# A change to a kernel

A Trainium2 kernel in raw Bass. Each change is traced through the code before it is run; then its result is given, and at the end why.

## The inputs

From the reference program:

~~~python
kernel_name = 'mk_vit_tower_d1_tok_img1024_r4_0bef9e'
~~~

The reference program's inputs, by name, type and shape:

~~~text
x: float32 [4, 512, 256, 4]
L0_tok_weight: float32 [256, 4]
L0_tok_weighted_sum: float32 [256, 256]
L0_attn_W_in: float32 [256, 1024]
L0_attn_conv_w: float32 [512, 1, 4]
L0_attn_conv_b: float32 [512]
L0_attn_W_x: float32 [512, 96]
L0_attn_W_dt: float32 [64, 512]
L0_attn_b_dt: float32 [512]
L0_attn_A_log: float32 [512, 16]
L0_attn_Dp: float32 [512]
L0_attn_W_out: float32 [512, 256]
L0_ffn_W_router: float32 [256, 4]
L0_ffn_W1: float32 [4, 256, 1024]
L0_ffn_b1: float32 [4, 1024]
L0_ffn_Wo: float32 [1024, 256]
L0_ffn_bo: float32 [256]
L0_ffn_ln_gamma: float32 [256]
L0_ffn_ln_beta: float32 [256]
~~~

## The kernel

This version passes the check below. Parts that the changes do not touch are left out, as marked.

~~~python
import concourse.bass as bass
from concourse import mybir
from contextlib import ExitStack
P = 128
BATCH, SEQ = 4, 512
IN, TAPD, D = 256, 4, 256
KT = IN * TAPD // P
DC = D // P
LAYERS = 4
STEPS = LAYERS * BATCH
INNER, STATE, CONV, RANK = 512, 16, 4, 64
NI = INNER // P
TC = SEQ // P
EXPERTS, FF = 4, 1024
FC = FF // P
XPROJ = RANK + 2 * STATE
GROUP = 4
NG = STATE // GROUP
HALF = NI // 2
U_SS, U_WIN, U_WX, U_BT, U_WDT, U_DUT = 0, 1, 9, 10, 11, 15
P_USES = 19
U_BACK, U_WOUT = 0, NI
O_USES = NI + DC
def build(nc, x_t, ws_t, w_t, w_in, conv_w, conv_b, w_x, w_dt, b_dt, a_log, d_skip, w_out,
          w_router, w1, b1, wo, bo, gamma, beta, out):
    f32 = mybir.dt.float32
    ALU = mybir.AluOpType
    ACT = mybir.ActivationFunctionType
    h_dram = nc.dram_tensor("h_dram", (BATCH, P, DC, SEQ), f32, kind="Internal").ap()
    x_dram = nc.dram_tensor("x_dram", (STEPS + BATCH, P, DC, SEQ), f32, kind="Internal").ap()
    c_dram = nc.dram_tensor("c_dram", (STEPS, STATE, SEQ), f32, kind="Internal").ap()
    ctx = ExitStack()
    with ctx:
        def sem(name):
            return ctx.enter_context(nc.semaphore(name))
        def tensors(stack):
            def sb(name, shape):
                return stack.enter_context(nc.sbuf_tensor(name, shape, f32))
            def pb(name, shape):
                return stack.enter_context(nc.psum_tensor(name, shape, f32))
            return sb, pb
# ... lines 42 to 44 left out
        mean_w = sb("mean_w", [P, P])
        ident_ready = sem("ident_ready")
        ones_ready = sem("ones_ready")
        x_stored = sem("x_stored")
        h_stored = sem("h_stored")
        tok = ExitStack()
        with tok:
# ... lines 52 to 54 left out
            wc = sb("wc", [P, KT, D])
            xT = sb("xT", [P, 2, KT, SEQ])
            h = sb("h", [P, 2, DC, SEQ])
            xc = sb("xc", [P, DC, SEQ])
            sq = sb("sq", [P, DC, SEQ])
            rstd = sb("rstd", [P, SEQ])
            xo = sb("xo", [P, 2, DC, SEQ])
# ... lines 62 to 67 left out
            tok_done = sem("tok_done")
            h_ready = sem("h_ready")
            mean_done = sem("mean_done")
            xc_ready = sem("xc_ready")
            sq_ready = sem("sq_ready")
            var_done = sem("var_done")
            ve_ready = sem("ve_ready")
            std_ready = sem("std_ready")
            rstd_ready = sem("rstd_ready")
            xo_ready = sem("xo_ready")
            with nc.Block() as block:
                @block.sync
                def _(sp):
                    for d in range(TAPD):
                        sp.dma_start(ws[d::TAPD, :, :], ws_t.rearrange("(kc i) o -> i kc o", kc=KT))\
                            .then_inc(tw_in, 16)
                        sp.dma_start(wd[d::TAPD, :], w_t[d, :].partition_broadcast(P // TAPD))\
                            .then_inc(tw_in, 16)
                    for par in range(2):
                        sp.dma_start(xT[:, par, :, :], x_t[par]).then_inc(xT_in[par], 16)
                    for b in range(BATCH):
                        sp.wait_ge(h_ready, b + 1)
                        sp.dma_start(h_dram[b], h[:, b % 2, :, :]).then_inc(h_stored, 16)
                        if b + 2 < BATCH:
                            sp.dma_start(xT[:, b % 2, :, :], x_t[b + 2]).then_inc(xT_in[b % 2], 16)
                        sp.wait_ge(xo_ready, b + 1)
                        sp.dma_start(x_dram[b], xo[:, b % 2, :, :]).then_inc(x_stored, 16)
                    sp.wait_ge(x_stored, 16 * BATCH)
                    sp.wait_ge(h_stored, 16 * BATCH)
                @block.gpsimd
                def _(pool):
                    nc.gpsimd.memset(ident[:, :], 0.0).then_inc(ident_ready, 1)
                    pool.wait_ge(ident_ready, 1)
                    nc.gpsimd.affine_select(out=ident[:, :], in_=ident[:, :], compare_op=ALU.not_equal,
                                            fill=1.0, base=0, pattern=[[-1, P]], channel_multiplier=1)\
                        .then_inc(ident_ready, 1)
                    nc.gpsimd.memset(ones[:, :], 1.0).then_inc(ones_ready, 1)
                    nc.gpsimd.memset(mean_w[:, :], 1.0 / D).then_inc(ones_ready, 1)
                @block.tensor
                def _(pe):
                    pe.wait_ge(wc_ready, 1)
                    pe.wait_ge(ones_ready, 2)
                    with pe.Fori(0, BATCH // 2) as j:
                        for par in range(2):
                            pe.wait_ge(xT_in[par], 16 * j + 16)
                            for m in range(DC):
                                for kc in range(KT):
                                    last = nc.tensor.matmul(tok_ps[:, par, m, :], wc[:, kc, m * P:(m + 1) * P],
                                                            xT[:, par, kc, :], start=kc == 0, stop=kc == KT - 1)
                            last.then_inc(tok_done, 1)
                            pe.wait_ge(h_ready, 2 * j + par + 1)
                            for m in range(DC):
                                last = nc.tensor.matmul(mean_ps[:, :], mean_w[:, :], h[:, par, m, :],
                                                        start=m == 0, stop=m == DC - 1)
                            last.then_inc(mean_done, 1)
                            pe.wait_ge(sq_ready, 2 * j + par + 1)
                            for m in range(DC):
                                last = nc.tensor.matmul(var_ps[:, :], mean_w[:, :], sq[:, m, :],
                                                        start=m == 0, stop=m == DC - 1)
                            last.then_inc(var_done, 1)
                @block.scalar
                def _(act):
                    with act.Fori(0, BATCH // 2) as j:
                        for par in range(2):
                            act.wait_ge(xc_ready, 2 * j + par + 1)
                            nc.scalar.activation(sq[:, :, :], xc[:, :, :], ACT.Square).then_inc(sq_ready, 1)
                            act.wait_ge(ve_ready, 2 * j + par + 1)
                            nc.scalar.activation(rstd[:, :], rstd[:, :], ACT.Sqrt).then_inc(std_ready, 1)
                @block.vector
                def _(dve):
                    dve.wait_ge(tw_in, 2 * TAPD * 16)
                    nc.vector.tensor_tensor(wc[:, :, :], ws[:, :, :], wd[:, :].unsqueeze(1).broadcast_to([P, KT, D]),
                                            ALU.mult).then_inc(wc_ready, 1)
                    with dve.Fori(0, BATCH // 2) as j:
                        for par in range(2):
                            n = 2 * j + par + 1
                            dve.wait_ge(tok_done, n)
                            dve.wait_ge(h_stored, 16 * (2 * j + par))
                            nc.vector.tensor_copy(h[:, par, :, :], tok_ps[:, par, :, :]).then_inc(h_ready, 1)
                            dve.wait_ge(mean_done, n)
                            nc.vector.tensor_tensor(xc[:, :, :], h[:, par, :, :],
                                                    mean_ps[:, :].unsqueeze(1).broadcast_to([P, DC, SEQ]),
                                                    ALU.subtract).then_inc(xc_ready, 1)
                            dve.wait_ge(var_done, n)
                            dve.wait_ge(xo_ready, n - 1)
                            nc.vector.tensor_scalar(rstd[:, :], var_ps[:, :], 1e-5, None, ALU.add)\
                                .then_inc(ve_ready, 1)
                            dve.wait_ge(std_ready, n)
                            nc.vector.reciprocal(rstd[:, :], rstd[:, :]).then_inc(rstd_ready, 1)
                            dve.wait_ge(rstd_ready, n)
                            dve.wait_ge(x_stored, 16 * (2 * j + par))
                            nc.vector.tensor_tensor(xo[:, par, :, :], xc[:, :, :],
                                                    rstd[:, :].unsqueeze(1).broadcast_to([P, DC, SEQ]),
                                                    ALU.mult).then_inc(xo_ready, 1)
        tok.close()
        mam = ExitStack()
        with mam:
            sb, pb = tensors(mam)
            w_in_sb = sb("w_in_sb", [P, DC, 2 * INNER])
            w_x_sb = sb("w_x_sb", [P, NI, XPROJ])
            w_dt_sb = sb("w_dt_sb", [RANK, INNER])
            w_out_sb = sb("w_out_sb", [P, NI, D])
            conv_w_sb = sb("conv_w_sb", [P, NI, CONV])
            vec_sb = sb("vec_sb", [P, 3, NI])
            neg_a = sb("neg_a", [P, NI, STATE])
            xt = sb("xt", [P, DC, SEQ])
# ... lines 174 to 199 left out
            o_full = sem("o_full")
# ... lines 201 to 231 left out
            def steps(eng, scan_step):
                scan_step(0, 0, True, False)
                with eng.Fori(0, (STEPS - 2) // 2) as j:
                    scan_step(2 * j + 1, 1, False, False)
                    scan_step(2 * j + 2, 0, False, False)
                scan_step(STEPS - 1, 1, False, True)
            with nc.Block() as block:
                @block.sync
                def _(sp):
                    sp.dma_start(w_in_sb[:, :, :], w_in.rearrange("(c p) n -> p c n", p=P)).then_inc(weights_in, 16)
                    sp.dma_start(w_x_sb[:, :, :], w_x.rearrange("(c p) n -> p c n", p=P)).then_inc(weights_in, 16)
                    sp.dma_start(w_dt_sb[:, :], w_dt).then_inc(weights_in, 16)
                    sp.dma_start(w_out_sb[:, :, :], w_out.rearrange("(c p) n -> p c n", p=P)).then_inc(weights_in, 16)
                    sp.dma_start(conv_w_sb[:, :, :], conv_w.rearrange("(c p) a n -> p c (a n)", p=P)).then_inc(weights_in, 16)
                    sp.dma_start(vec_sb[:, 0, :], conv_b).then_inc(weights_in, 16)
                    sp.dma_start(vec_sb[:, 1, :], b_dt).then_inc(weights_in, 16)
                    sp.dma_start(vec_sb[:, 2, :], d_skip).then_inc(weights_in, 16)
                    sp.dma_start(neg_a[:, :, :], a_log.rearrange("(c p) n -> p c n", p=P)).then_inc(weights_in, 16)
                    sp.dma_start(xt[:, :, :], x_dram[0]).then_inc(x_loaded, 16)
                    sp.wait_ge(dbl_ready, 1)
                    sp.dma_start(c_dram[0], dbl[RANK + STATE:, :]).then_inc(c_stored, 16)
                    sp.wait_ge(c_stored, 16)
                    sp.dma_start(c_rep[:, 0, :, :], c_dram[0, 0:GROUP].partition_broadcast(P)).then_inc(c_in[0], 16)
                    def scan_step(k, q, first, last):
                        def value(v):
                            return v if first or last else sp.snap(v)
                        kp, ks, slot = value(k + 1), value(k + 0), value(k + BATCH - 1)
                        used = [value(2 * STATE * k + 2 * GROUP * g) for g in range(NG)]
                        x_there, xt_read = value(16 * k + 32), value(k + 1)
                        x_made, dbl_made = value(DC * k), value(k + 2)
                        def spread(step, g, groups_used):
                            if not (first and groups_used == 0):
                                sp.wait_ge(hc_ready, used[groups_used])
                            sp.dma_start(c_rep[:, g % 2, :, :],
                                         c_dram[step, g * GROUP:(g + 1) * GROUP].partition_broadcast(P))\
                                .then_inc(c_in[g % 2], 16)
                        if not last:
                            sp.wait_ge(xn_ready, xt_read)
                            sp.wait_ge(x_stored, x_there)
                            sp.dma_start(xt[:, :, :], x_dram[kp]).then_inc(x_loaded, 16)
                        spread(ks, 1, 0)
                        spread(ks, 2, 1)
                        spread(ks, 3, 2)
                        if not first:
                            sp.wait_ge(x_out_ready, x_made)
                            sp.dma_start(x_dram[slot], x_out[:, :, :]).then_inc(x_stored, 16)
                        if not last:
                            sp.wait_ge(dbl_ready, dbl_made)
                            sp.dma_start(c_dram[kp], dbl[RANK + STATE:, :]).then_inc(c_stored, 16)
                            sp.wait_ge(hc_ready, used[NG - 1])
                            sp.wait_ge(c_stored, x_there)
                            sp.dma_start(c_rep[:, 0, :, :], c_dram[kp, 0:GROUP].partition_broadcast(P))\
                                .then_inc(c_in[0], 16)
                    steps(sp, scan_step)
                    sp.wait_ge(x_out_ready, DC * STEPS)
                    sp.dma_start(x_dram[STEPS + BATCH - 1], x_out[:, :, :]).then_inc(x_stored, 16)
                @block.gpsimd
                def _(pool):
                    nc.gpsimd.memset(x_in[:, :, 0:CONV - 1], 0.0).then_inc(setup, 1)
                    def scan_step(k, q, first, last):
                        for s in range(STATE):
                            g = s // GROUP
                            if s % GROUP == 0:
                                pool.wait_ge(c_in[g % 2], 16 * (2 * k + g // 2 + 1))
                            for half in range(2):
                                pool.wait_ge(scanned, NI * (STATE * k + s) + HALF * (half + 1))
                                part = hid[:, s % 2, half * HALF:(half + 1) * HALF, :]
                                nc.gpsimd.tensor_tensor(part, part, c_rep[:, g % 2, s % GROUP, :].unsqueeze(1)
                                                        .broadcast_to([P, HALF, SEQ]), ALU.mult).then_inc(hc_ready, 1)
                    steps(pool, scan_step)
                @block.scalar
                def _(act):
                    act.wait_ge(weights_in, 9 * 16)
                    nc.scalar.activation(neg_a[:, :, :], neg_a[:, :, :], ACT.Exp).then_inc(a_exp, 1)
                    def project(s, kp, q, first):
                        if s == 5:
                            act.wait_ge(ss_ready, kp + 1)
                            nc.scalar.activation(norm[:, :], norm[:, :], ACT.Sqrt).then_inc(norm_ready, 1)
                        if s in (7, 8):
                            for m in (2 * (s - 7), 2 * (s - 7) + 1):
# ... lines 312 to 342 left out
                        if s == 15:
                            for tc in range(TC):
                                n = U_DUT + tc
                                act.wait_ge(p_full, P_USES * kp + n + 1)
                                nc.scalar.activation(du_t[:, q, tc, :], shared[n % 2][:, :], ACT.Copy)\
                                    .then_inc(du_t_ready, 1)
                    def output(s, ko):
                        if s == 4:
                            for m in range(DC):
                                n = U_WOUT + m
                                act.wait_ge(o_full, O_USES * ko + n + 1)
                                act.wait_ge(x_stored, 16 * (ko + BATCH))
                                nc.scalar.activation(x_out[:, m, :], shared[n % 2][:, :], ACT.Copy)\
                                    .then_inc(x_out_ready, 1)
                    for s in range(STATE):
                        project(s, 0, 0, True)
                    def scan_step(k, q, first, last):
                        for s in range(STATE):
                            if s == 0:
# ... lines 362 to 383 left out
                def _(dve):
                    dve.wait_ge(a_exp, 1)
                    nc.vector.tensor_scalar(neg_a[:, :, :], neg_a[:, :, :], -1.0, None, ALU.mult).then_inc(setup, 1)
                    nc.vector.tensor_scalar(conv_w_sb[:, :, :], conv_w_sb[:, :, :], 0.5, None, ALU.mult).then_inc(setup, 1)
                    nc.vector.tensor_scalar(vec_sb[:, 0, :], vec_sb[:, 0, :], 0.5, None, ALU.mult).then_inc(setup, 1)
                    nc.vector.tensor_scalar(w_out_sb[:, :, :], w_out_sb[:, :, :], 0.5, None, ALU.mult).then_inc(setup, 1)
                    dve.wait_ge(setup, 5)
                    def project(s, kp, q, first):
                        if s == 2:
                            dve.wait_ge(x_loaded, 16 * (kp + 1))
                            if not first:
                                dve.wait_ge(p_full, P_USES * kp - (P_USES - U_WX))
                            nc.vector.tensor_tensor(xn[:, :, :], xt[:, :, :], xt[:, :, :], ALU.mult).then_inc(squares, 1)
                        if s == 3:
                            dve.wait_ge(p_full, P_USES * kp + U_SS + 1)
# ... lines 399 to 402 left out
                        if s == 5:
                            dve.wait_ge(norm_ready, kp + 1)
                            nc.vector.reciprocal(norm[:, :], norm[:, :]).then_inc(rnorm_ready, 1)
                            dve.wait_ge(rnorm_ready, kp + 1)
                            nc.vector.scalar_tensor_tensor(xn[:, :, :], xt[:, :, :], float(D) ** 0.5,
                                                           norm[:, :].unsqueeze(1).broadcast_to([P, DC, SEQ]),
                                                           ALU.mult, ALU.mult).then_inc(xn_ready, 1)
                        if s in (7, 8):
                            for d in (2 * (s - 7), 2 * (s - 7) + 1):
                                dve.wait_ge(x_in_ready, NI * kp + d + 1)
                                nc.vector.tensor_scalar(u[:, q, d, :], x_in[:, d, CONV - 1:],
                                                        conv_w_sb[:, d, CONV - 1:CONV], vec_sb[:, 0, d:d + 1],
                                                        ALU.mult, ALU.add).then_inc(conv_step, 1)
                                for t in range(1, CONV):
                                    tap = CONV - 1 - t
                                    dve.wait_ge(conv_step, CONV * (NI * kp + d) + t)
                                    nc.vector.scalar_tensor_tensor(u[:, q, d, :], x_in[:, d, tap:tap + SEQ],
                                                                   conv_w_sb[:, d, tap:tap + 1], u[:, q, d, :],
                                                                   ALU.mult, ALU.add).then_inc(conv_step, 1)
                        if s in (9, 10):
                            for m in (2 * (s - 9), 2 * (s - 9) + 1):
# ... lines 424 to 428 left out
                        if s == 9:
                            for d in range(NI):
                                dve.wait_ge(tanh_u_ready, NI * kp + d + 1)
                                nc.vector.scalar_tensor_tensor(u[:, q, d, :], tmp[:, d, :], 1.0, u[:, q, d, :],
                                                               ALU.add, ALU.mult).then_inc(u_ready, 1)
                        if s == 11:
                            n = U_BT
# ... lines 436 to 438 left out
                        if s in (11, 12):
                            for d in ((0,) if s == 11 else range(1, NI)):
                                n = U_WDT + d
                                dve.wait_ge(p_full, P_USES * kp + n + 1)
                                nc.vector.tensor_scalar(delta[:, q, d, :], shared[n % 2][:, :], vec_sb[:, 1, d:d + 1],
                                                        None, ALU.add).then_inc(v_ready, 1)
                        if s == 12:
                            dve.wait_ge(v_ready, NI * (kp + 1))
                            dve.wait_ge(u_ready, NI * (kp + 1))
                            nc.vector.scalar_tensor_tensor(tmp[:, :, :], delta[:, q, :, :], -1.0, delta[:, q, :, :],
                                                           ALU.mult, ALU.min)\
                                .then_inc(abs_ready, 1)
                        if s == 13:
                            dve.wait_ge(log_ready, kp + 1)
                            nc.vector.scalar_tensor_tensor(delta[:, q, :, :], delta[:, q, :, :], 0.0, tmp[:, :, :],
                                                           ALU.max, ALU.add).then_inc(delta_ready, 1)
                            dve.wait_ge(delta_ready, kp + 1)
                            nc.vector.tensor_tensor(tmp[:, :, :], delta[:, q, :, :], u[:, q, :, :], ALU.mult)\
                                .then_inc(du_ready, 1)
                    def output(s, ko, q):
                        if s == 1:
                            for d in range(NI):
                                dve.wait_ge(summed, 2 * STATE * (ko + 1))
                                dve.wait_ge(o_full, O_USES * ko)
                                nc.vector.tensor_copy(y_sb[:, d, :], y_ps[d][:, :]).then_inc(y_out, 1)
                        if s == 2:
                            for d in range(NI):
                                n = U_BACK + d
                                dve.wait_ge(o_full, O_USES * ko + n + 1)
                                nc.vector.scalar_tensor_tensor(y_sb[:, d, :], u[:, q, d, :], vec_sb[:, 2, d:d + 1],
                                                               shared[n % 2][:, :], ALU.mult, ALU.add)\
                                    .then_inc(skip_ready, 1)
                                dve.wait_ge(skip_ready, NI * ko + d + 1)
                                nc.vector.tensor_tensor(y_sb[:, d, :], y_sb[:, d, :], gate[:, q, d, :], ALU.mult)\
                                    .then_inc(gated, 1)
                    for s in range(STATE):
                        project(s, 0, 0, True)
                    def scan_step(k, q, first, last):
                        for s in range(STATE):
                            i = STATE * k + s
# ... lines 479 to 494 left out
                def _(pe):
                    pe.wait_ge(setup, 5)
                    pe.wait_ge(weights_in, 9 * 16)
                    def turned(dst, src):
                        for c in range(len(src)):
                            last = nc.tensor.transpose(dst[:, c * P:(c + 1) * P], src[c], ident[:, :])
                        return last
                    def project(s, kp, bank_free):
# ... lines 503 to 541 left out
                        if s in (11, 12):
                            for d in ((0,) if s == 11 else range(1, NI)):
# ... lines 544 to 548 left out
                                nc.tensor.matmul(shared[n % 2][:, :], w_dt_sb[:, d * P:(d + 1) * P], dbl[0:RANK, :],
                                                 start=True, stop=True).then_inc(p_full, 1)
                        if s in (14, 15):
                            pe.wait_ge(du_ready, kp + 1)
                            for c in (2 * (s - 14), 2 * (s - 14) + 1):
# ... lines 554 to 558 left out
                                turned(shared[n % 2], [tmp[:, d, c * P:(c + 1) * P] for d in range(NI)])\
                                    .then_inc(p_full, 1)
                    def output(s, ko, bank_free):
                        if s == 2:
                            for d in range(NI):
# ... lines 564 to 566 left out
                                else:
                                    pe.wait_ge(skip_ready, NI * ko + d - 1)
                                pe.wait_ge(y_out, NI * ko + d + 1)
                                turned(shared[n % 2], [y_sb[:, d, c * P:(c + 1) * P] for c in range(TC)])\
                                    .then_inc(o_full, 1)
                        if s == 3:
                            pe.wait_ge(gated, NI * (ko + 1))
                            for m in range(DC):
                                n = U_WOUT + m
                                pe.wait_ge(skip_ready, NI * ko + NI - 1 + m)
                                for d in range(NI):
                                    last = nc.tensor.matmul(shared[n % 2][:, :], w_out_sb[:, d, m * P:(m + 1) * P],
                                                            y_sb[:, d, :], start=d == 0, stop=d == NI - 1)
                                last.then_inc(o_full, 1)
                    def sum_states(k, s, half):
                        pe.wait_ge(hc_ready, 2 * (STATE * k + s) + half + 1)
                        for d in (HALF * half, HALF * half + 1):
                            if s == 0:
                                pe.wait_ge(y_out, NI * k)
                            for c in range(TC):
                                last = nc.tensor.matmul(y_ps[d][:, c * P:(c + 1) * P],
                                                        hid[:, s % 2, d, c * P:(c + 1) * P], ident[:, :],
                                                        start=s == 0 and c == 0, stop=s == STATE - 1,
                                                        is_transpose=True, skip_group_check=True)
                        last.then_inc(summed, 1)
                    def scan_step(k, q, first, last_step):
                        for s in range(STATE):
                            i = STATE * k + s
                            for half in range(2):
                                if s >= 2:
                                    sum_states(k, s - 2, half)
                                elif not first:
                                    sum_states(k - 1, STATE - 2 + s, half)
                                for d in (HALF * half, HALF * half + 1):
                                    if d == 0:
                                        pe.wait_ge(dub_ready, TC * (i + 1))
                                    if not (first and s == 0 and d < 2):
                                        pe.wait_ge(scanned, NI * i + d - 1)
                                    turned(b_ps[d % 2], [dub_t[:, s % 2, c, d * P:(d + 1) * P] for c in range(TC)])\
                                        .then_inc(b_ready, 1)
                            if not first:
                                output(s, k - 1, lambda: pe.wait_ge(du_t_ready, TC * (k + (0 if last_step else 1))))
                            if not last_step:
                                q_of[0] = 1 - q
                                def bank_free(bank):
                                    if first:
                                        pe.wait_ge(du_t_ready, TC)
                                    else:
                                        pe.wait_ge(x_out_ready, DC * (k - 1) + 1 + bank)
# ... lines 616 to 627 left out
        with ffn:
# ... lines 629 to 662 left out
            gelu_ready = sem("gelu_ready")
            out_done = sem("out_done")
            res_stored = sem("res_stored")
            WORK = EXPERTS + FC
# ... lines 667 to 669 left out
            V = {name: i + 1 for i, name in enumerate(names)}
            NV = len(names)
            with nc.Block() as block:
                @block.sync
                def _(sp):
                    sp.dma_start(wr_sb[:, :, :], w_router.rearrange("(c p) e -> p c e", p=P)).then_inc(fw_in, 16)
                    for e in range(EXPERTS):
                        sp.dma_start(w1_sb[:, :, e, :], w1[e].rearrange("(c p) n -> p c n", p=P)).then_inc(fw_in, 16)
                    sp.dma_start(wo_sb[:, :, :], wo.rearrange("(c p) n -> p c n", p=P)).then_inc(fw_in, 16)
                    for i, v in enumerate((bo, gamma, beta)):
                        sp.dma_start(fvec[:, i, :], v).then_inc(fw_in, 16)
                    sp.wait_ge(rows_zero, 2)
                    for e in range(EXPERTS):
                        sp.dma_start(b1_rows[32 * e:32 * e + 1, :], b1[e:e + 1, :]).then_inc(fw_in, 16)
                    sp.wait_ge(x_stored, 16 * (STEPS + BATCH))
                    sp.wait_ge(h_stored, 16 * BATCH)
                    sp.dma_start(hb[:, :, :], h_dram[0]).then_inc(hx_in, 16)
                    sp.dma_start(xb[:, :, :], x_dram[STEPS]).then_inc(hx_in, 16)
                    def finish(b, nxt):
                        sp.wait_ge(v_step, NV * b + NV)
                        if nxt is not None:
                            sp.dma_start(hb[:, :, :], h_dram[nxt]).then_inc(hx_in, 16)
                            sp.dma_start(xb[:, :, :], x_dram[nxt + STEPS]).then_inc(hx_in, 16)
                        sp.dma_start(out[b], res[:, :, :]).then_inc(res_stored, 16)
                    with sp.Fori(0, BATCH - 1) as b:
                        finish(b, sp.snap(b + 1))
                    finish(BATCH - 1, None)
                    sp.wait_ge(res_stored, 16 * BATCH)
                @block.gpsimd
                def _(pool):
                    nc.gpsimd.memset(b1_rows[:, :], 0.0).then_inc(rows_zero, 1)
                    nc.gpsimd.memset(chosen_rows[:, :], 0.0).then_inc(rows_zero, 1)
                @block.scalar
                def _(act):
                    with act.Fori(0, BATCH) as b:
                        def root(part, n):
                            act.wait_ge(v_step, NV * b + V["xc" if part == 0 else "yc"])
                            nc.scalar.activation(fsq[:, :, :], (z if part == 0 else y)[:, :, :], ACT.Square)\
                                .then_inc(sq_ready, 1)
                            act.wait_ge(v_step, NV * b + V["ve" if part == 0 else "ve2"])
                            nc.scalar.activation(frs[:, :], frs[:, :], ACT.Sqrt).then_inc(root_ready, 1)
                        root(0, 0)
                        for e in range(EXPERTS):
                            act.wait_ge(work_done, WORK * b + e + 1)
                            nc.scalar.activation(logit[:, e, :], work_ps[e % 4][:, :], ACT.Copy).then_inc(logit_ready, 1)
                        for c in range(FC):
                            act.wait_ge(work_done, WORK * b + EXPERTS + c + 1)
                            act.wait_ge(out_done, b)
                            nc.scalar.activation(inter[:, c, :], work_ps[c % 4][:, :], ACT.Gelu).then_inc(gelu_ready, 1)
                        root(1, 1)
                @block.vector
                def _(dve):
                    dve.wait_ge(fw_in, 13 * 16)
                    nc.vector.tensor_copy(wr_rep[:, :, :, :], wr_sb[:, :, :].unsqueeze(3)
                                          .broadcast_to([P, DC, EXPERTS, P])).then_inc(wr_ready, 1)
                    dve.wait_ge(rows_zero, 2)
                    wide = [P, DC, SEQ]
                    with dve.Fori(0, BATCH) as b:
                        def after(name):
                            dve.wait_ge(v_step, NV * b + V[name])
                        def norm(src, dst, stat, eps):
                            dve.wait_ge(stat_done, 4 * b + stat)
                            nc.vector.tensor_tensor(dst, src, stat_ps[0][:, :].unsqueeze(1).broadcast_to(wide),
                                                    ALU.subtract).then_inc(v_step, 1)
                            dve.wait_ge(stat_done, 4 * b + stat + 1)
                            nc.vector.tensor_scalar(frs[:, :], stat_ps[1][:, :], eps, None, ALU.add).then_inc(v_step, 1)
                            dve.wait_ge(root_ready, 2 * b + (stat + 1) // 2)
                            nc.vector.reciprocal(frs[:, :], frs[:, :]).then_inc(v_step, 1)
                            after("rs" if stat == 1 else "rs2")
                            nc.vector.tensor_tensor(dst, dst, frs[:, :].unsqueeze(1).broadcast_to(wide), ALU.mult)\
                                .then_inc(v_step, 1)
                        dve.wait_ge(hx_in, 32 * b + 32)
                        nc.vector.tensor_tensor(hb[:, :, :], hb[:, :, :], xb[:, :, :], ALU.add).then_inc(v_step, 1)
                        norm(hb[:, :, :], z[:, :, :], 1, 1e-5)
                        dve.wait_ge(logit_ready, EXPERTS * b + EXPERTS)
                        a, r = rem[:, 0, :], rem[:, 1, :]
                        L = [logit[:, e, :] for e in range(EXPERTS)]
                        C = [chosen[:, e, :] for e in range(EXPERTS)]
# ... lines 748 to 754 left out
                        after("ge0")
                        nc.vector.tensor_scalar(r, C[0], -1.0, 1.0, ALU.mult, ALU.add).then_inc(v_step, 1)
                        for e, ge in ((1, "ge1"), (2, "ge2")):
                            tt(C[e], L[e], a, ALU.is_ge).then_inc(v_step, 1)
                            after(ge)
                            tt(C[e], C[e], r, ALU.mult).then_inc(v_step, 1)
                            after(f"one{e}")
                            tt(r if e == 1 else C[3], r, C[e], ALU.subtract).then_inc(v_step, 1)
                            after("rem1" if e == 1 else "one3")
                        for e in range(EXPERTS):
                            nc.vector.tensor_copy(chosen_rows[32 * e:32 * e + 1, :], chosen[32 * e:32 * e + 1, e, :])\
                                .then_inc(v_step, 1)
                        for e in range(EXPERTS):
                            tt(zm[:, e, :, :], z[:, :, :], C[e].unsqueeze(1).broadcast_to(wide), ALU.mult)\
                                .then_inc(v_step, 1)
                        dve.wait_ge(out_done, b + 1)
                        for m in range(DC):
                            ins = nc.vector.scalar_tensor_tensor(y[:, m, :], out_ps[:, m, :], fvec[:, 0, m:m + 1],
                                                                 z[:, m, :], ALU.add, ALU.add)
                        ins.then_inc(v_step, 1)
                        norm(y[:, :, :], y[:, :, :], 3, 1e-12)
                        after("yn")
                        dve.wait_ge(res_stored, 16 * b)
                        for m in range(DC):
                            ins = nc.vector.tensor_scalar(res[:, m, :], y[:, m, :], fvec[:, 1, m:m + 1],
                                                          fvec[:, 2, m:m + 1], ALU.mult, ALU.add)
                        ins.then_inc(v_step, 1)
                        after("scaled")
                        tt(res[:, :, :], res[:, :, :], hb[:, :, :], ALU.add).then_inc(v_step, 1)
                @block.tensor
                def _(pe):
                    pe.wait_ge(wr_ready, 1)
                    with pe.Fori(0, BATCH) as b:
                        def moments(src, step):
                            pe.wait_ge(v_step, NV * b + V[step])
                            for m in range(DC):
                                last = nc.tensor.matmul(stat_ps[0][:, :], mean_w[:, :], src[:, m, :],
                                                        start=m == 0, stop=m == DC - 1)
                            last.then_inc(stat_done, 1)
                            pe.wait_ge(sq_ready, 2 * b + (1 if step == "h2" else 2))
                            for m in range(DC):
                                last = nc.tensor.matmul(stat_ps[1][:, :], mean_w[:, :], fsq[:, m, :],
                                                        start=m == 0, stop=m == DC - 1)
                            last.then_inc(stat_done, 1)
                        moments(hb, "h2")
                        pe.wait_ge(v_step, NV * b + V["z"])
                        pe.wait_ge(gelu_ready, FC * b)
                        for e in range(EXPERTS):
                            for m in range(DC):
                                last = nc.tensor.matmul(work_ps[e][:, :], wr_rep[:, m, e, :], z[:, m, :],
                                                        start=m == 0, stop=m == DC - 1)
                            last.then_inc(work_done, 1)
                        pe.wait_ge(v_step, NV * b + V["zm3"])
                        for c in range(FC):
                            if c >= 4:
                                pe.wait_ge(gelu_ready, FC * b + c - 3)
                            cols = slice(c * P, (c + 1) * P)
                            nc.tensor.matmul(work_ps[c % 4][:, :], b1_rows[:, cols], chosen_rows[:, :],
                                             start=True, stop=False)
                            for e in range(EXPERTS):
                                for m in range(DC):
                                    last = nc.tensor.matmul(work_ps[c % 4][:, :], w1_sb[:, m, e, cols],
                                                            zm[:, e, m, :], start=False,
                                                            stop=e == EXPERTS - 1 and m == DC - 1)
                            last.then_inc(work_done, 1)
                        for c in range(FC):
                            pe.wait_ge(gelu_ready, FC * b + c + 1)
                            for m in range(DC):
                                last = nc.tensor.matmul(out_ps[:, m, :], wo_sb[:, c, m * P:(m + 1) * P],
                                                        inter[:, c, :], start=c == 0, stop=c == FC - 1)
                        last.then_inc(out_done, 1)
                        moments(y, "y")
        ffn.close()
_INS = ["L0_attn_W_in", "L0_attn_conv_w", "L0_attn_conv_b", "L0_attn_W_x", "L0_attn_W_dt", "L0_attn_b_dt",
        "L0_attn_A_log", "L0_attn_Dp", "L0_attn_W_out", "L0_ffn_W_router", "L0_ffn_W1", "L0_ffn_b1",
        "L0_ffn_Wo", "L0_ffn_bo", "L0_ffn_ln_gamma", "L0_ffn_ln_beta"]
def kernel(**inputs):
# ... lines 832 to 845 left out
    for name, a in laid.items():
        arrays[name] = np.ascontiguousarray(a)
        args.append(nc.dram_tensor(name, a.shape, mybir.dt.float32, kind="ExternalInput").ap())
    out = nc.dram_tensor("out", (BATCH, P, DC, SEQ), mybir.dt.float32, kind="ExternalOutput").ap()
# ... lines 850 to 853 left out
~~~

## The check

Each version is built for the chip and then run in the instruction-level simulator with its race detector on. The run must end, and the outputs must be finite and agree with the reference within bounds. A version can fail by a data race, a semaphore race, a deadlock, NaN or inf, wrong values, a read of memory that it has not written, or a refusal by the build. The simulator fills memory that was never written with NaN and refuses most reads of bytes that still belong to an earlier tile.

## Change 1, to the kernel above

~~~diff
--- before.py
+++ after.py
@@ -107,58 +107,61 @@
                 def _(pe):
                     pe.wait_ge(wc_ready, 1)
                     pe.wait_ge(ones_ready, 2)
-                    with pe.Fori(0, BATCH // 2) as j:
-                        for par in range(2):
-                            pe.wait_ge(xT_in[par], 16 * j + 16)
-                            for m in range(DC):
-                                for kc in range(KT):
-                                    last = nc.tensor.matmul(tok_ps[:, par, m, :], wc[:, kc, m * P:(m + 1) * P],
-                                                            xT[:, par, kc, :], start=kc == 0, stop=kc == KT - 1)
-                            last.then_inc(tok_done, 1)
-                            pe.wait_ge(h_ready, 2 * j + par + 1)
-                            for m in range(DC):
-                                last = nc.tensor.matmul(mean_ps[:, :], mean_w[:, :], h[:, par, m, :],
-                                                        start=m == 0, stop=m == DC - 1)
-                            last.then_inc(mean_done, 1)
-                            pe.wait_ge(sq_ready, 2 * j + par + 1)
-                            for m in range(DC):
-                                last = nc.tensor.matmul(var_ps[:, :], mean_w[:, :], sq[:, m, :],
-                                                        start=m == 0, stop=m == DC - 1)
-                            last.then_inc(var_done, 1)
+                    for b in range(BATCH):
+                        par = b % 2
+                        pe.wait_ge(xT_in[par], 16 * (b // 2 + 1))
+                        for m in range(DC):
+                            for kc in range(KT):
+                                last = nc.tensor.matmul(tok_ps[:, par, m, :], wc[:, kc, m * P:(m + 1) * P],
+                                                        xT[:, par, kc, :], start=kc == 0, stop=kc == KT - 1)
+                        last.then_inc(tok_done, 1)
+                        pe.wait_ge(h_ready, b + 1)
+                        for m in range(DC):
+                            last = nc.tensor.matmul(mean_ps[:, :], mean_w[:, :], h[:, par, m, :],
+                                                    start=m == 0, stop=m == DC - 1)
+                        last.then_inc(mean_done, 1)
+                        pe.wait_ge(sq_ready, b + 1)
+                        for m in range(DC):
+                            last = nc.tensor.matmul(var_ps[:, :], mean_w[:, :], sq[:, m, :],
+                                                    start=m == 0, stop=m == DC - 1)
+                        last.then_inc(var_done, 1)
                 @block.scalar
                 def _(act):
-                    with act.Fori(0, BATCH // 2) as j:
-                        for par in range(2):
-                            act.wait_ge(xc_ready, 2 * j + par + 1)
-                            nc.scalar.activation(sq[:, :, :], xc[:, :, :], ACT.Square).then_inc(sq_ready, 1)
-                            act.wait_ge(ve_ready, 2 * j + par + 1)
-                            nc.scalar.activation(rstd[:, :], rstd[:, :], ACT.Sqrt).then_inc(std_ready, 1)
+                    for b in range(BATCH):
+                        par = b % 2
+                        act.wait_ge(xc_ready, b + 1)
+                        nc.scalar.activation(sq[:, :, :], xc[:, :, :], ACT.Square).then_inc(sq_ready, 1)
+                        act.wait_ge(ve_ready, b + 1)
+                        nc.scalar.activation(rstd[:, :], rstd[:, :], ACT.Sqrt).then_inc(std_ready, 1)
                 @block.vector
                 def _(dve):
                     dve.wait_ge(tw_in, 2 * TAPD * 16)
                     nc.vector.tensor_tensor(wc[:, :, :], ws[:, :, :], wd[:, :].unsqueeze(1).broadcast_to([P, KT, D]),
                                             ALU.mult).then_inc(wc_ready, 1)
-                    with dve.Fori(0, BATCH // 2) as j:
-                        for par in range(2):
-                            n = 2 * j + par + 1
-                            dve.wait_ge(tok_done, n)
-                            dve.wait_ge(h_stored, 16 * (2 * j + par))
-                            nc.vector.tensor_copy(h[:, par, :, :], tok_ps[:, par, :, :]).then_inc(h_ready, 1)
-                            dve.wait_ge(mean_done, n)
-                            nc.vector.tensor_tensor(xc[:, :, :], h[:, par, :, :],
-                                                    mean_ps[:, :].unsqueeze(1).broadcast_to([P, DC, SEQ]),
-                                                    ALU.subtract).then_inc(xc_ready, 1)
-                            dve.wait_ge(var_done, n)
-                            dve.wait_ge(xo_ready, n - 1)
-                            nc.vector.tensor_scalar(rstd[:, :], var_ps[:, :], 1e-5, None, ALU.add)\
-                                .then_inc(ve_ready, 1)
-                            dve.wait_ge(std_ready, n)
-                            nc.vector.reciprocal(rstd[:, :], rstd[:, :]).then_inc(rstd_ready, 1)
-                            dve.wait_ge(rstd_ready, n)
-                            dve.wait_ge(x_stored, 16 * (2 * j + par))
-                            nc.vector.tensor_tensor(xo[:, par, :, :], xc[:, :, :],
-                                                    rstd[:, :].unsqueeze(1).broadcast_to([P, DC, SEQ]),
-                                                    ALU.mult).then_inc(xo_ready, 1)
+                    for b in range(BATCH):
+                        par = b % 2
+                        n = b + 1
+                        dve.wait_ge(tok_done, n)
+                        if b >= 2:
+                            dve.wait_ge(h_stored, 16 * (b - 1))
+                        nc.vector.tensor_copy(h[:, par, :, :], tok_ps[:, par, :, :]).then_inc(h_ready, 1)
+                        dve.wait_ge(mean_done, n)
+                        nc.vector.tensor_tensor(xc[:, :, :], h[:, par, :, :],
+                                                mean_ps[:, :].unsqueeze(1).broadcast_to([P, DC, SEQ]),
+                                                ALU.subtract).then_inc(xc_ready, 1)
+                        dve.wait_ge(var_done, n)
+                        if b:
+                            dve.wait_ge(xo_ready, b)
+                        nc.vector.tensor_scalar(rstd[:, :], var_ps[:, :], 1e-5, None, ALU.add)\
+                            .then_inc(ve_ready, 1)
+                        dve.wait_ge(std_ready, n)
+                        nc.vector.reciprocal(rstd[:, :], rstd[:, :]).then_inc(rstd_ready, 1)
+                        dve.wait_ge(rstd_ready, n)
+                        if b >= 2:
+                            dve.wait_ge(x_stored, 16 * (b - 1))
+                        nc.vector.tensor_tensor(xo[:, par, :, :], xc[:, :, :],
+                                                rstd[:, :].unsqueeze(1).broadcast_to([P, DC, SEQ]),
+                                                ALU.mult).then_inc(xo_ready, 1)
         tok.close()
         mam = ExitStack()
         with mam:
@@ -459,7 +462,6 @@
                         if s == 1:
                             for d in range(NI):
                                 dve.wait_ge(summed, 2 * STATE * (ko + 1))
-                                dve.wait_ge(o_full, O_USES * ko)
                                 nc.vector.tensor_copy(y_sb[:, d, :], y_ps[d][:, :]).then_inc(y_out, 1)
                         if s == 2:
                             for d in range(NI):
@@ -714,7 +716,6 @@
                             nc.scalar.activation(logit[:, e, :], work_ps[e % 4][:, :], ACT.Copy).then_inc(logit_ready, 1)
                         for c in range(FC):
                             act.wait_ge(work_done, WORK * b + EXPERTS + c + 1)
-                            act.wait_ge(out_done, b)
                             nc.scalar.activation(inter[:, c, :], work_ps[c % 4][:, :], ACT.Gelu).then_inc(gelu_ready, 1)
                         root(1, 1)
                 @block.vector
@@ -724,7 +725,7 @@
                                           .broadcast_to([P, DC, EXPERTS, P])).then_inc(wr_ready, 1)
                     dve.wait_ge(rows_zero, 2)
                     wide = [P, DC, SEQ]
-                    with dve.Fori(0, BATCH) as b:
+                    def sequence(b, first):
                         def after(name):
                             dve.wait_ge(v_step, NV * b + V[name])
                         def norm(src, dst, stat, eps):
@@ -774,13 +775,17 @@
                         ins.then_inc(v_step, 1)
                         norm(y[:, :, :], y[:, :, :], 3, 1e-12)
                         after("yn")
-                        dve.wait_ge(res_stored, 16 * b)
+                        if not first:
+                            dve.wait_ge(res_stored, 16 * b)
                         for m in range(DC):
                             ins = nc.vector.tensor_scalar(res[:, m, :], y[:, m, :], fvec[:, 1, m:m + 1],
                                                           fvec[:, 2, m:m + 1], ALU.mult, ALU.add)
                         ins.then_inc(v_step, 1)
                         after("scaled")
                         tt(res[:, :, :], res[:, :, :], hb[:, :, :], ALU.add).then_inc(v_step, 1)
+                    sequence(0, True)
+                    with dve.Fori(1, BATCH) as b:
+                        sequence(b, False)
                 @block.tensor
                 def _(pe):
                     pe.wait_ge(wr_ready, 1)
@@ -798,7 +803,6 @@
                             last.then_inc(stat_done, 1)
                         moments(hb, "h2")
                         pe.wait_ge(v_step, NV * b + V["z"])
-                        pe.wait_ge(gelu_ready, FC * b)
                         for e in range(EXPERTS):
                             for m in range(DC):
                                 last = nc.tensor.matmul(work_ps[e][:, :], wr_rep[:, m, e, :], z[:, m, :],
~~~

### Trace

1. The diff, in its order.
   - Token block, PE: `Fori` over j and par becomes a Python loop over `b`. It touches `xT_in[par]`, `tok_done`, `h_ready`, `mean_done`, `sq_ready`, `var_done`.
   - Token block, ACT: unrolled in the same way. It touches `sq`, `rstd`, `sq_ready`, `std_ready`.
   - Token block, DVE: unrolled. `h_stored` goes from 16·b to 16·(b-1) for b≥2 and no wait below that; `x_stored` changes likewise; the `xo_ready` wait is skipped at b=0.
   - Scan phase, DVE `output`, s==1: `wait_ge(o_full, O_USES * ko)` removed, before the writes of `y_sb`.
   - FFN, ACT: `wait_ge(out_done, b)` removed, before the write of `inter`.
   - FFN, DVE: loop body becomes `sequence(b, first)`, called with 0 and then in `Fori(1, BATCH)`; the `res_stored` wait is skipped for the first.
   - FFN, PE: `wait_ge(gelu_ready, FC * b)` removed, before the writes of `work_ps[e]`.

2. PE and ACT unrolling. For b=0,1,2,3 the `xT_in[par]` wait is 16,16,32,32. The old `16*j+16` gave the same values. `h_ready` and `sq_ready` wait 1,2,3,4, as before. ACT waits for `xc_ready` and `ve_ready` 1..4, as before. Operands and shapes are unchanged. Nothing moves here.

3. DVE `xo_ready`: `if b: wait_ge(xo_ready, b)` gives 1,2,3 where the old code had 0,1,2,3. A wait for 0 holds nothing, so it is the same.

4. DVE `h_stored`. Old thresholds: 0,16,32,48. New: none, none, 16, 32. The buffer is `h[:, par]`, so the write at b=2 must follow the store of b=0, which reads `h[:, 0]`. By count, 16 is one store. Question: can the 16 come only from store 0?
   - SP issues `sp.dma_start(h_dram[b], h[:, b % 2, :, :]).then_inc(h_stored, 16)` after `sp.wait_ge(h_ready, b + 1)`. Between stores 0 and 1 it issues the load of x_t[2], waits for `xo_ready` 1, issues the x store, then waits for `h_ready` 2.
   - In the old code `h_ready` 2 came from a `tensor_copy` placed after `wait_ge(h_stored, 16)`, so store 1 was issued only after store 0 had landed in full. Every threshold had one possible source.
   - In the new code the copy of b=1 waits only for `tok_done` 2. `xo_ready` 1 depends on `rstd_ready`, `std_ready` and `var_done`, none of which waits for a store. Nothing in the chain from store 0's issue to store 1's issue includes store 0's completion.

5. So at b=2, `dve.wait_ge(h_stored, 16)` can stand with stores 0 and 1 both issued. `h_ready` 2 is raised by DVE itself before its b=2 copy, and SP may issue store 1 at any moment after that. Could both being on SP's queue order them? The Trainium skill (DMA: Bandwidth & Descriptors) says completion is not FIFO per issuing engine, and that two in-flight DMAs sharing one semaphore can fill each other's count, because each SDMA engine posts its own +1. Sixteen may be part of store 0 and part of store 1, or store 1 entirely. The wait can thus be met by different increments, and the following `tensor_copy` into `h[:, 0]` is then not ordered with store 0's read. At b=3 the threshold 32 has the same flaw between stores 1 and 2: store 2 is issued after a count of 16 only, while store 1 may still be open.

6. DVE `x_stored`. Store 0 of `xo[:, 0]` is issued after `xo_ready` 1, store 1 after `xo_ready` 2. The write of `xo[:, 1]` at b=1 no longer waits for `x_stored` 16. At b=2 the wait for 16 therefore has the same two sources, x stores 0 and 1. The end of SP's stream waits for 64 on each semaphore, which is a full total and unambiguous, but it comes too late to help. The same finding holds a second time.

7. For comparison, the scan phase: step k=3 waits for `x_stored` 80 for slot 4, and slot 5's store comes at k=2. There ACT's `act.wait_ge(x_stored, 16 * (ko + BATCH))`, 80 at ko=1, precedes the `x_out` write that slot 5 stores. Store 5 is issued only after 80 is full, so that wait has a single source. The token block has lost precisely this kind of chain.

8. Removed `o_full` wait. `y_sb` at ko is rewritten while the W_out matmuls of ko-1 might still read it. DVE first waits for `summed` 2·16·(ko+1). That count is completed by `sum_states(ko, 15, 1)`, issued in step ko+1 at s=1. The matmuls of output ko-1 were issued in step ko at s=3, earlier on PE. The skill's TensorE page states that matmuls start and complete in program order, so the `summed` wait closes it. For ko=0 there is no earlier reader.

9. Removed `out_done` wait. `inter[:, c]` at b=1, c=0 follows `work_done` 12·1+4+1=17. PE issued that matmul after the out matmuls of b=0, and by the same in-order completion they have finished reading `inter`. Closed by `act.wait_ge(work_done, WORK * b + EXPERTS + c + 1)`.

10. Removed `gelu_ready` wait. At b=1 the router matmuls overwrite `work_ps[0..3]`, which ACT last read for c=4..7 of b=0. PE already passed `pe.wait_ge(gelu_ready, FC * b + c + 1)` with c=7, which is 8, at the end of b=0. The count 8 equals the removed threshold FC·1. Closed.

11. `sequence`. At b=0 the skipped wait was for 0. At b=1,2,3 the wait is 16,32,48; SP stores `out[b]` only after `v_step` reaches NV·b+NV, which DVE reaches after that wait, so each threshold has one source. `V` thresholds use b=0 as a plain integer. The lines defining `tt` are partly left out; the visible uses fit the function body.

12. Weighing. Three removals are covered. The two weakened thresholds in the token block are not: `h_stored` 16 at b=2 is met first, then `x_stored` 16. The counts are right as numbers, so values may well come out correct on an ordinary schedule, and every count is reached, so no hang follows. A data race on `h[:, 0]` is the consequence of the ambiguous count; the primary fault is a wait that store 1's increments can meet in place of store 0's. The forecast is a semaphore race on `h_stored`.

Verdict before the run: it fails with a semaphore race (chance of passing: 10 in 100).

### Result

The version failed with a semaphore race.

~~~text
SemaphoreRace: DVE (I-242) waits for semaphore $102 x_stored >= 16, which can be met by SP (I-66) (incremented it to 16) and also by SP (I-71) (incremented it to 32): on hardware the wait may pass after either.
~~~

## Trying a fix

Step 6 found this fault: I-242 is the DVE wait for `x_stored` 16 at b=2, and I-66 and I-71 are the `x_dram` stores 0 and 1. SP must issue each store only after the full earlier count, which keeps DVE's relaxed thresholds; step 5's `h_stored` gets the same.

~~~diff
--- before.py
+++ after.py
@@ -88,8 +88,12 @@
                     for b in range(BATCH):
                         sp.wait_ge(h_ready, b + 1)
+                        if b:
+                            sp.wait_ge(h_stored, 16 * b)
                         sp.dma_start(h_dram[b], h[:, b % 2, :, :]).then_inc(h_stored, 16)
                         if b + 2 < BATCH:
                             sp.dma_start(xT[:, b % 2, :, :], x_t[b + 2]).then_inc(xT_in[b % 2], 16)
                         sp.wait_ge(xo_ready, b + 1)
+                        if b:
+                            sp.wait_ge(x_stored, 16 * b)
                         sp.dma_start(x_dram[b], xo[:, b % 2, :, :]).then_inc(x_stored, 16)
                     sp.wait_ge(x_stored, 16 * BATCH)
~~~

Store b is issued only after 16·b has arrived, so its increments are ordered after those that DVE's wait for 16·(b-1) counted, and both buffers' waits name one store. The new SP waits depend only on stores already issued, so no cycle arises, and the final counts stay 64. What remains is a fault hidden behind this one in the scan or FFN removals, which steps 8 to 10 find covered. Chance of passing: 90 in 100.

The patched version passed the check.

The pass confirms that with both SP waits no DVE wait can be met by two stores; the patched version was not run on a chip. It cures the fault and keeps DVE's late waits, giving up the overlap of successive stores on each semaphore. "SP must issue" is too strong: DVE waits for 16·b from b=1 would also do. The `h_stored` hunk answers no message and was not tested alone; the hindsight shows that the code already orders that wait.

## Why change 1 failed

The deciding rule is in the message, and the Trainium skill's DMA page supports it: a DMA's increments come from engines that finish independently, and two DMAs in flight on one semaphore can fill each other's count. Before the change, DVE's wait for the full earlier count stood in front of the write that released the next store. A chip could overwrite `xo[:, 0]` while store 0 still reads it (not run).

The trace in hindsight. The forecast was right about the kind of failure. Step 6 decided it and holds the reported wait.

Step 12 is false in "The forecast is a semaphore race on `h_stored`": the message names `x_stored`. The `h_stored` wait does stand earlier in DVE's order, and no message reports it.

Steps 5 and 12 are also false where they say that this wait can be met by mixed stores and leaves `h[:, 0]` open. SP issues the load of `x_t[2]` behind h store 0 on the same queue, and both transfers span 128 partitions and so use all 16 engines. Each engine's increment for the load lands after its share of the store and that share's increment. DVE's copy at b=2 waits for `tok_done` 3, which PE raises only after `xT_in[0]` 32, so store 0 has landed before the wait for 16 begins. The load of `x_t[3]` does the same for h store 1 at b=3. DVE waits for no such load issued behind x store 0, so `x_stored` 16 has no such cover.

The patched version still lacks the `o_full`, `out_done` and `gelu_ready` waits that the change removed, and it keeps the `sequence` split, which agrees with steps 8 to 11 in the simulator. Step 11 leaned on `tt`, whose definition is not printed.

To carry over. When an early wait on a DMA completion semaphore is dropped or its threshold lowered, check whether a later DMA on the same semaphore can be issued before the earlier one has landed. If so, a threshold below the full total issued does not identify the earlier DMA, unless the later DMA's increments are ordered after the wait or another wait already shows that the earlier DMA has landed.
